# A change to a kernel

A Trainium2 kernel in raw Bass. Each change is traced through the code before it is run; then its result is given, and at the end why.

## The inputs

The reference program's inputs, by name, type and shape:

~~~text
L0_attn_x: float32 [4, 1024, 256]
L0_attn_w_qkv: float32 [6144, 256]
L0_attn_w_out: float32 [256, 2048]
L0_ffn_up_kernel: float32 [256, 1024]
L0_ffn_up_bias: float32 [1024]
L0_ffn_down_kernel: float32 [1024, 256]
L0_ffn_down_bias: float32 [256]
~~~

## The kernel

This version passes the check below. Parts that the changes do not touch are left out, as marked.

~~~python
import math
from contextlib import ExitStack
import numpy as np
import concourse.bass as bass
from concourse import mybir
F32 = mybir.dt.float32
F32R = mybir.dt.float32r
U32 = mybir.dt.uint32
ACT = mybir.ActivationFunctionType
ALU = mybir.AluOpType
AXX = mybir.AxisListType.X
BATCH, SEQ, DIM = 4, 1024, 256
HEADS, HEAD = 16, 128
FF = 1024
P = 128
TOK = BATCH * SEQ
TILES = TOK // P
BT = SEQ // P
CT = DIM // P
# ... lines 20 to 22 left out
EPS = 1e-5
HALF = SEQ // 2
PAIRS = BATCH * HEADS // 2
# ... lines 26 to 28 left out
MX_COLS = 2 * DIM * FF // P
MX_STEP = MX_COLS // (PAIRS // 2)
LN_STEP = TILES // (PAIRS // 2)
def layer(nc, d):
    with ExitStack() as ctx:
        def sb(name, shape, dt=F32):
            return ctx.enter_context(nc.sbuf_tensor(name, shape, dt))
        def sem(name):
            return ctx.enter_context(nc.semaphore(name))
        def pb(name, shape):
            return ctx.enter_context(nc.psum_tensor(name, shape, F32))
        ident = sb("ident", [P, P])
        cos = sb("cos", [P, SEQ])
        sin = sb("sin", [P, SEQ])
        seq_parts = sb("seq_parts", [P, BATCH, 2, CT, SEQ], F32R)
        x_hi, x_lo = seq_parts[:, 0, 0], seq_parts[:, 0, 1]
        w_raw = sb("w_raw", [P, CT, WCOLS])
        w_parts = sb("w_parts", [P, 2, CT, WCOLS], F32R)
        w_hi, w_lo = w_parts[:, 0], w_parts[:, 1]
        wo_raw = sb("wo_raw", [P, 2, DIM])
        wo_hi = sb("wo_hi", [P, 2, DIM], F32R)
        wo_lo = sb("wo_lo", [P, 2, DIM], F32R)
        qk_hi, qk_lo = seq_parts[:, 1], seq_parts[:, 2]
        v_hi = seq_parts[:, 3].rearrange("p a c (t n) -> p a (c t) n", n=2 * HEAD)
        v_lo = sb("v_lo", [P, 2, BT, 2 * HEAD], F32R)
        rope_a = sb("rope_a", [P, 2, HALF])
        rope_b = sb("rope_b", [P, 2, HALF])
        probs = sb("probs", [P, 4, SEQ])
        pt_hi = sb("pt_hi", [P, 2, BT, CHUNK], F32R)
        pt_lo = sb("pt_lo", [P, 2, BT, CHUNK], F32R)
        o_hi = sb("o_hi", [P, 2, CHUNK], F32R)
        o_lo = sb("o_lo", [P, 2, CHUNK], F32R)
        y = sb("y", [P, BT, DIM])
# ... lines 62 to 64 left out
        ln_x = sb("ln_x", [P, LN_STEP, DIM])
        ln_xn = sb("ln_xn", [P, LN_STEP, DIM])
        ln_hi = sb("ln_hi", [P, CT, LN_STEP * P], F32R)
        ln_lo = sb("ln_lo", [P, CT, LN_STEP * P], F32R)
        ln_mean = sb("ln_mean", [P, BT])
        ln_sq = sb("ln_sq", [P, BT])
        ln_var = sb("ln_var", [P, BT])
        ln_guess = sb("ln_guess", [P, BT])
        ln_step = sb("ln_step", [P, BT])
        ln_rstd = sb("ln_rstd", [P, BT])
        minus_half = sb("minus_half", [P, BT])
# ... lines 76 to 86 left out
        y_in = probs[:, 1:3, :].rearrange("p s (t c) -> p s t c", c=DIM)
        y_out = y[:, :, :].rearrange("p (s t) c -> p s t c", s=2)
        up_bias = sb("up_bias", [P, FT])
        down_bias = sb("down_bias", [P, DIM])
        s_ps = [pb(f"s_ps{i}", [P, SEQ]) for i in range(2)]
        turn_ps = pb("turn_ps", [P, 2, 4, P])
        t_ps = [turn_ps[:, 0], turn_ps[:, 1]]
        up_ps = [s_ps[0][:, 0:HALF], s_ps[0][:, HALF:SEQ]]
        y_ps = [s_ps[1][:, :].rearrange("p (t c) -> p t c", c=DIM),
                turn_ps[:, :, :, :].rearrange("p a b c -> p (a b c)").rearrange("p (t c) -> p t c", c=DIM)]
# ... lines 97 to 99 left out
        FIRST_BANKS = [w_ps[:, :], o_ps[:, :], s_ps[1][:, 0:512], s_ps[1][:, 512:1024], flat(t_ps[0]), flat(t_ps[1]),
                       w_ps[:, :], o_ps[:, :], flat(t_ps[0]), flat(t_ps[1])]
        const_loaded = sem("const_loaded")
        ident_loaded = sem("ident_loaded")
        x_ready = sem("x_ready")
        PARTS = {"qk0": slice(0, 256), "qk1": slice(256, 512), "v": slice(512, 768)}
        w_loaded = {k: sem(f"w_loaded_{k}") for k in PARTS}
        w_hi_ready = {k: sem(f"w_hi_{k}") for k in PARTS}
        w_lo_ready = {k: sem(f"w_lo_{k}") for k in PARTS}
        wo_loaded = [sem(f"wo_loaded{i}") for i in range(2)]
        wo_hi_ready = [sem(f"wo_hi{i}") for i in range(2)]
# ... lines 111 to 117 stand in the diff
        scores_ready = sem("scores_ready")
        max_ready = sem("max_ready")
        probs_ready = sem("probs_ready")
        pt_ready = sem("pt_ready")
        pt_hi_ready = sem("pt_hi_ready")
        pt_lo_ready = sem("pt_lo_ready")
        o_ready = sem("o_ready")
        o_hi_ready = sem("o_hi_ready")
        o_lo_ready = sem("o_lo_ready")
        inv_ready = sem("inv_ready")
        out_ready = sem("out_ready")
        y_added = sem("y_added")
# ... lines 130 to 135 stand in the diff
        ln_guess_ready = sem("ln_guess_ready")
        ln_xn_ready = sem("ln_xn_ready")
        ln_turned = sem("ln_turned")
        ln_hi_ready = sem("ln_hi_ready")
        ln_lo_ready = sem("ln_lo_ready")
        ln_stored = sem("ln_stored")
        half_ready = sem("half_ready")
        first_turned = sem("first_turned")
        first_hi = sem("first_hi")
        ln_link = sem("ln_link")
        mx_loaded = sem("mx_loaded")
# ... lines 147 to 164 left out
        GROUPS = {(3, 0): (0, "qk0", 0), (3, 1): (1, "qk0", 1), (4, 0): (2, "qk0", 2), (4, 1): (3, "v", 0),
                  (5, 0): (4, "qk0", 3), (5, 1): (5, "v", 1), (6, 0): (6, "v", 2), (6, 1): (7, "v", 3),
                  (7, 0): (8, "qk1", 0), (7, 1): (9, "qk1", 1), (0, 0): (10, "qk1", 2), (1, 0): (11, "qk1", 3)}
        FIRST_GROUPS = sorted(GROUPS.values())[:10]
# ... lines 169 to 178 left out
        def qk_number(part, n):
            return n + (4 if part == "qk1" else 0)
        def qk_slot(part, n):
            return (0 if part == "qk0" else 1), 1 - n // 2, n % 2
        PEELED = 4
        ROUNDS = PAIRS // 2
        def steps(eng, step):
            for k in range(PEELED):
                step(0, k, True, False)
            with eng.Fori(0, ROUNDS - 1) as i:
                for k in range(PEELED, PEELED + 16):
                    if k < 16:
                        step(i, k, False, False)
                    else:
                        step(i + 1, k - 16, False, False)
            for k in range(PEELED, 18):
# ... lines 195 to 200 stand in the diff
        def _(sp):
            def load_part(p, pw, part, first=False):
                if not first:
                    sp.wait_ge(w_lo_ready[part], p)
                    sp.wait_ge(w_hi_ready[part], p)
                sp.dma_start(w_raw[:, :, PARTS[part]], d["w_qkv"][pw][:, :, PARTS[part]]).then_inc(w_loaded[part], 16)
            def load_wo(p, pw, h, first=False):
                if not first:
                    sp.wait_ge(wo_lo_ready[h], p)
                    sp.wait_ge(wo_hi_ready[h], p)
                sp.dma_start(wo_raw[:, h, :], d["w_out"][pw][:, h, :]).then_inc(wo_loaded[h], 16)
            def load_x(b):
                cols = bass.ds(b * SEQ, SEQ)
                sp.dma_start(x_hi[:, :, :].bitcast(F32), d["xnt"][0][:, :, cols]).then_inc(x_ready, 16)
                sp.dma_start(x_lo[:, :, :].bitcast(F32), d["xnt"][1][:, :, cols]).then_inc(x_ready, 16)
            def load_y(b, c):
                sp.dma_start(y[:, 2 * c:2 * c + 2, :], d["x"][:, bass.ds(b * BT + 2 * c, 2), :]).then_inc(y_loaded[c], 16)
            def store_y(b, c):
                sp.wait_ge(y_added, b * 64 + 61 + c)
                sp.dma_start(d["y"][:, bass.ds(b * BT + 2 * c, 2), :], y[:, 2 * c:2 * c + 2, :]).then_inc(y_stored, 16)
            def load_ln(i):
                sp.dma_start(ln_x[:, :, :], d["x"][:, bass.ds(ln_tile(i), LN_STEP), :]).then_inc(ln_loaded, 16)
            def load_mx(i):
                sp.dma_start(mx_raw[:, :], d["mx_rows"][:, bass.ds(i * MX_STEP, MX_STEP)]).then_inc(mx_loaded, 16)
            def store_ln(i):
                sp.wait_ge(ln_lo_ready, i + 1)
                tok = bass.ds(ln_tile(i) * P, LN_STEP * P)
# ... lines 228 to 234 left out
            load_part(0, 0, "qk0", True)
            sp.dma_start(ident[:, :], d["ident"]).then_inc(ident_loaded, 16)
            load_part(0, 0, "v", True)
            for name, dst in (("cos", cos), ("sin", sin)):
                sp.dma_start(dst[:, :], d[name]).then_inc(const_loaded, 16)
            load_part(0, 0, "qk1", True)
# ... lines 241 to 244 left out
            def pair(b, j):
                p = b * PAIRS_PER_SEQ + j
                load_part(p, j, "qk0")
                load_part(p, j, "v")
                load_part(p, j, "qk1")
# ... lines 250 to 253 left out
                elif not isinstance(b, int) or j > 1:
# ... lines 255 to 285 left out
            sp.dma_start(down_bias[:, :], d["down_bias"].to_broadcast([P, DIM])).then_inc(bias_loaded, 16)
# ... lines 287 to 290 left out
            for n in range(2):
                cols = slice(n * MX_COLS // 2, (n + 1) * MX_COLS // 2)
                dst = (up_w[:, :], down_w)[n]
                sp.dma_start(dst.bitcast(F32), d["mx"][:, cols]).then_inc(mx_w_loaded[n], 16)
# ... lines 295 to 299 left out
            load_seq(2)
            sp.wait_ge(o_ready, PAIRS * 8)
            load_seq(3)
            for c in range(4):
                store_y(BATCH - 1, c)
            sp.wait_ge(y_stored, 64 * BATCH)
            with sp.Fori(0, GROUPS_FF // 2 - 1) as b:
                for n in range(2):
                    store_rows(b * 2 + n, n)
                    load_rows(b * 2 + n + 2, n)
            for n in range(2):
# ... lines 311 to 332 stand in the diff
                cols = PARTS[part]
                pool.wait_ge(w_hi_ready[part], p + 1)
                nc.gpsimd.tensor_tensor(w_lo[:, :, cols], w_raw[:, :, cols], w_hi[:, :, cols].bitcast(F32),
                                        ALU.subtract).then_inc(w_lo_ready[part], 1)
            def wo_low(p, h):
# ... lines 338 to 358 stand in the diff
                k8 = k % 8
                more = not (last and k >= 8)
                p = i * 2 + k // 8
                if k8 == 0 and more:
                    w_low(p + 1, "qk0")
                    w_low(p + 1, "v")
                if k8 == 3:
                    wo_low(p, 1)
                if k8 == 4 and more:
                    w_low(p + 1, "qk1")
# ... lines 369 to 379 stand in the diff
                for n in range(2):
                    pool.wait_ge(y_in_loaded[n], (b + 1) * 16)
                    for t in range(GT):
                        ins = nc.gpsimd.tensor_tensor(y_in[:, n, t], y_in[:, n, t], down_bias[:, :], ALU.add)
                    ins.then_inc(y_biased, 1)
        @block.scalar
        def _(act):
            def w_high(p, part, first=False):
                cols = PARTS[part]
                act.wait_ge(w_loaded[part], (p + 1) * 16)
                if not first:
                    act.wait_ge(proj_ready, p * 12 - (0 if part == "qk1" else 4))
                nc.scalar.activation(w_hi[:, :, cols], w_raw[:, :, cols], ACT.Copy).then_inc(w_hi_ready[part], 1)
            def wo_high(p, h, first=False):
                act.wait_ge(wo_loaded[h], (p + 1) * 16)
                if not first:
                    act.wait_ge(out_ready, p * 8 - (4 if h == 0 else 0))
                nc.scalar.activation(wo_hi[:, h, :], wo_raw[:, h, :], ACT.Copy).then_inc(wo_hi_ready[h], 1)
            def take_group(p, place, part, n, parity, bank, first=False):
                act.wait_ge(proj_ready, p * 12 + place + 1)
                if part == "v":
                    nc.scalar.activation(v_hi[:, parity, 2 * n:2 * n + 2, :], bank.rearrange("p (a b) -> p a b", a=2),
# ... lines 402 to 408 stand in the diff
                h = HEAD // 2
                nc.scalar.activation(a, bank, ACT.Copy, scale=scale)
                nc.scalar.activation(b[0:h], bank[h:P], ACT.Copy, scale=scale)
                nc.scalar.activation(b[h:P], bank[0:h], ACT.Copy, scale=scale).then_inc(rope_in, 1)
            def exponentials(t, k2):
                act.wait_ge(max_ready, t + 1)
                col = k2 % 16
                nc.scalar.activation(probs[:, k2 % 4, :], s_ps[k2 % 2][:, :], ACT.Exp, bias=neg_max[:, col:col + 1],
                                     accum_out=row_sum[:, col:col + 1]).then_inc(probs_ready, 1)
            def high_tile(t, k2):
                for h in range(2):
                    act.wait_ge(pt_ready, t * 2 + h + 1)
                    nc.scalar.activation(pt_hi[:, (k2 // 2) % 2, 4 * h:4 * h + 4, (k2 % 2) * P:(k2 % 2 + 1) * P],
                                         t_ps[h][:, :, :], ACT.Copy).then_inc(pt_hi_ready, 1)
# ... lines 423 to 443 stand in the diff
                take_group(0, place, part, n, 0, bank, True)
            exponentials(0, 0)
            exponentials(1, 1)
            def step(i, k, first, last):
                c = i * 16 + k
                t = c * 2
                p = i * 2 + k // 8
                more = not (last and k >= 8)
                tail = last and k >= 16
                if k % 8 == 0 and more and not tail:
                    w_high(p + 1, "qk0")
# ... lines 455 to 457 left out
                if k % 8 == 4 and more:
                    w_high(p + 1, "qk1")
                if k % 8 == 6 and more:
                    wo_high(p + 1, 0)
                g = None if tail or (first and k == 0) else group_at(k - 1, 1, last)
                if g:
                    take_group(i * 2 + g[3], *g[:3], g[3] % 2, w_ps[:, :])
                if (k - 1, 1) == LN_SLOT:
                    act.wait_ge(ln_turned, i + 1)
                    nc.scalar.activation(ln_hi[:, :, :], w_ps[:, :].rearrange("p (a b) -> p a b", a=CT),
                                         ACT.Copy).then_inc(ln_hi_ready, 1)
                if (k - 1, 1) == MX_SLOT:
                    act.wait_ge(mx_turned_ready, i + 1)
                    nc.scalar.activation(mx_turned[:, :], w_ps[:, 0:MX_STEP], ACT.Copy).then_inc(mx_copied, 1)
# ... lines 472 to 478 stand in the diff
                    if not (last and k == 15):
                        exponentials(t + 2, 2 * k + 2)
                    high_tile(t + 1, 2 * k + 1)
                    if not (last and k == 15):
                        exponentials(t + 3, 2 * k + 3)
                if not (first and k == 0) and not (last and k == 17):
                    high_out(c - 1, (k - 1) % 2)
                if k == 14:
                    act.wait_ge(ln_stored, (i + 1) * 32)
                    act.wait_ge(mx_stored, (i + 1) * 16)
            steps(act, step)
            def gelu(g, f, first):
# ... lines 491 to 493 left out
                nc.scalar.activation(g_full[:, f % 2, :], up_ps[f % 2], ACT.Gelu_apprx_tanh,
                                     bias=up_bias[:, f:f + 1]).then_inc(gelu_ready, 1)
# ... lines 496 to 502 left out
        def _(dve):
            def v_low(p, n, parity, bank):
                dve.wait_ge(v_hi_ready, p * 4 + n + 1)
                hi = v_hi[:, parity, 2 * n:2 * n + 2, :]
                nc.vector.tensor_tensor(v_lo[:, parity, 2 * n:2 * n + 2, :], bank.rearrange("p (a b) -> p a b", a=2),
                                        hi.bitcast(F32), ALU.subtract).then_inc(v_lo_ready, 1)
            def row_max(t, k2):
                dve.wait_ge(scores_ready, t + 1)
                nc.vector.tensor_reduce(neg_max[:, k2 % 16:k2 % 16 + 1], s_ps[k2 % 2][:, :], AXX, ALU.max,
                                        negate=True).then_inc(max_ready, 1)
            def low_tile(t, k2):
                for h in range(2):
                    dve.wait_ge(pt_hi_ready, t * 2 + h + 1)
                    at = (slice(None), (k2 // 2) % 2, slice(4 * h, 4 * h + 4), slice((k2 % 2) * P, (k2 % 2 + 1) * P))
                    nc.vector.tensor_tensor(pt_lo[at], t_ps[h][:, :, :], pt_hi[at].bitcast(F32),
                                            ALU.subtract).then_inc(pt_lo_ready, 1)
            def invert(c, k2):
                dve.wait_ge(probs_ready, c * 2 + 2)
                at = slice(k2 % 16, k2 % 16 + 2)
                nc.vector.reciprocal(inv_sum[:, at], row_sum[:, at]).then_inc(inv_ready, 1)
            def low_out(c, slot):
                dve.wait_ge(o_hi_ready, c + 1)
                nc.vector.tensor_tensor(o_lo[:, slot, :], o_ps[:, 0:CHUNK], o_hi[:, slot, :].bitcast(F32),
                                        ALU.subtract).then_inc(o_lo_ready, 1)
            def add_out(c, k, b):
                dve.wait_ge(out_ready, c + 1)
                dve.wait_ge(inv_ready, c + 1)
                dve.wait_ge(y_loaded[k % 4], (b + 1) * 16)
                for n in range(2):
                    col = (2 * k + n) % 16
                    rows = y[:, 2 * (k % 4) + n, :]
# ... lines 534 to 561 stand in the diff
            blocks = lambda a: a[:, :].rearrange("p (a b) -> p a b", b=BLOCK)
            wide = lambda a: a[:, :].rearrange("p (a o) -> p a o", o=1).to_broadcast([P, MX_STEP // BLOCK, BLOCK])
            MX_OWN = 17
            def quantise(i, part):
                def link(n, ins):
                    ins.then_inc(mx_link, 1)
                    dve.wait_ge(mx_link, i * MX_OWN + n)
                at_least = lambda mid: nc.vector.scalar_tensor_tensor(
                    mx_q[:, :], mx_abs[:, :], mid, mx_q[:, :], ALU.is_ge, ALU.add)
                if part == 0:
                    dve.wait_ge(mx_loaded, (i + 1) * 16)
                    link(1, nc.vector.tensor_scalar(mx_abs[:, :].bitcast(U32), mx_raw[:, :].bitcast(U32), 0x7FFFFFFF,
                                                    None, ALU.bitwise_and))
                    link(2, nc.vector.tensor_reduce(mx_amax[:, :], blocks(mx_abs), AXX, ALU.max))
                if part == 1:
# ... lines 577 to 579 left out
                    link(5, nc.vector.tensor_scalar(mx_half[:, :], mx_amax[:, :], 0.125, None, ALU.mult))
                    link(6, nc.vector.reciprocal(mx_inv[:, :], mx_amax[:, :]))
                    link(7, nc.vector.tensor_scalar(mx_inv[:, :], mx_inv[:, :], 4.0, None, ALU.mult))
                if part == 2:
                    link(8, nc.vector.tensor_tensor(blocks(mx_abs), blocks(mx_abs), wide(mx_inv), ALU.mult))
                    link(9, nc.vector.tensor_scalar(mx_q[:, :], mx_abs[:, :], 5.0, 2.0, ALU.is_ge, ALU.mult))
# ... lines 586 to 588 left out
                if part == 4:
                    link(12, nc.vector.tensor_scalar(mx_q[:, :], mx_q[:, :], 2.0, None, ALU.mult))
                    link(13, at_least(1.75))
                if part == 5:
                    link(14, at_least(1.25))
                    link(15, at_least(0.75))
                if part == 6:
                    nc.vector.tensor_scalar(mx_raw[:, :].bitcast(U32), mx_raw[:, :].bitcast(U32), 0x80000000, None,
                                            ALU.bitwise_and)
                    link(16, at_least(0.25))
                if part == 7:
# ... lines 600 to 622 stand in the diff
                c = i * 16 + k
                t = c * 2
                tail = last and k >= 16
                has_out = not (first and k < 2)
                g = None if tail or (first and k == 0) else group_at(k - 1, 1, last)
                if g and g[1] == "v":
                    v_low(i * 2 + g[3], g[2], g[3] % 2, w_ps[:, :])
                if (k - 1, 1) == LN_SLOT:
                    dve.wait_ge(ln_hi_ready, i + 1)
                    nc.vector.tensor_tensor(ln_lo[:, :, :], w_ps[:, :].rearrange("p (a b) -> p a b", a=CT),
                                            ln_hi[:, :, :].bitcast(F32), ALU.subtract).then_inc(ln_lo_ready, 1)
                if not tail:
                    low_tile(t, 2 * k)
# ... lines 636 to 644 stand in the diff
                    g = group_at(k, 0, last)
                    if g and g[1] == "v":
                        v_low(i * 2 + g[3], g[2], g[3] % 2, w_ps[:, :])
                    if not (last and k == 15):
                        row_max(t + 3, 2 * k + 3)
                if has_out:
                    add_out(c - 2, (k - 2) % 16, (i // 4) if k >= 2 else ((i - 1) // 4))
                if not tail:
                    low_tile(t + 1, 2 * k + 1)
                if not (first and k == 0) and not (last and k == 17):
# ... lines 655 to 661 stand in the diff
            def split_gelu(g, f, first):
                dve.wait_ge(gelu_ready, g * FT + f + 1)
                if not (first and f < 4):
                    dve.wait_ge(down_ready, g * FT + f - 3)
                nc.vector.tensor_copy(g_hi[:, f % 4, :], g_full[:, f % 2, :]).then_inc(g_hi_ready, 1)
                dve.wait_ge(g_hi_ready, g * FT + f + 1)
                nc.vector.tensor_tensor(g_lo[:, f % 4, :], g_full[:, f % 2, :], g_hi[:, f % 4, :].bitcast(F32),
                                        ALU.subtract).then_inc(g_lo_ready, 1)
            def sum_rows(g, n, h, rounds):
                if h == 0:
                    dve.wait_ge(y_stored, 64 * BATCH)
# ... lines 673 to 676 left out
                rows = slice(2 * h, 2 * h + 2)
                nc.vector.tensor_tensor(y_out[:, n, rows], y_ps[n][:, rows], y_in[:, n, rows], ALU.add).then_inc(rows_ready, 1)
# ... lines 679 to 693 left out
        def _(pe):
            def chain(out, terms, inc=None):
                for n, (w, m) in enumerate(terms):
                    ins = nc.tensor.matmul(out, w, m, start=(n == 0), stop=(n == len(terms) - 1))
                if inc is not None:
                    ins.then_inc(inc, 1)
            def project(part, n, bank):
                if part == "v":
                    cols = PARTS["v"]
                    for t in range(2):
                        tok = slice((2 * n + t) * P, (2 * n + t + 1) * P)
                        chain(bank[:, t * 256:(t + 1) * 256],
                              [term for c in range(CT) for term in
                               ((x_hi[:, c, tok], w_hi[:, c, cols]), (x_hi[:, c, tok], w_lo[:, c, cols]),
                                (x_lo[:, c, tok], w_hi[:, c, cols]))],
# ... lines 709 to 712 left out
                cols, tok = slice(col, col + HEAD), slice(half * HALF, (half + 1) * HALF)
                chain(bank, [term for c in range(CT) for term in
                             ((w_hi[:, c, cols], x_hi[:, c, tok]), (w_hi[:, c, cols], x_lo[:, c, tok]),
                              (w_lo[:, c, cols], x_hi[:, c, tok]))], proj_ready)
            def bank_free(i, k, slot, first, last):
                before = [(k, s) for s in range(slot)][::-1] + [(k - n, s) for n in (1, 2) for s in (2, 1, 0)]
                for kk, s in before:
# ... lines 720 to 731 left out
                    if g:
# ... lines 733 to 735 left out
                        else:
                            pe.wait_ge(rope_in, p * 8 + qk_number(g[1], g[2]) + 1)
                        return
            def scores(k2, p, tile_ready):
                head = (k2 // 8) % 2
                if tile_ready:
                    pe.wait_ge(qk_ready, p * 8 + 4 * (head + 1))
                tile = (k2 % 8) * P
                q_hi, q_lo = qk_hi[:, head, 0, tile:tile + P], qk_lo[:, head, 0, tile:tile + P]
                for h in range(2):
                    keys = slice(h * HALF, (h + 1) * HALF)
                    k_hi, k_lo = qk_hi[:, head, 1, keys], qk_lo[:, head, 1, keys]
                    chain(s_ps[k2 % 2][:, keys], ((q_hi, k_hi), (q_hi, k_lo), (q_lo, k_hi)),
                          scores_ready if h == 1 else None)
            def turn(t, k2, first):
                pe.wait_ge(probs_ready, t + 1)
                for h in range(2):
                    if not first:
                        pe.wait_ge(pt_lo_ready, t * 2 + h - 1)
                    for j in range(4):
                        kt = 4 * h + j
                        ins = nc.tensor.transpose(t_ps[h][:, j, :], probs[:, k2 % 4, kt * P:(kt + 1) * P], ident[:, :])
                    ins.then_inc(pt_ready, 1)
            def values(c, k, p, first):
# ... lines 760 to 765 left out
                cols = slice(head * HEAD, (head + 1) * HEAD)
                chain(o_ps[:, 0:CHUNK],
                      [term for kt in range(BT) for term in
                       ((v_hi[:, parity, kt, cols], pt_hi[:, slot, kt, :]), (v_hi[:, parity, kt, cols], pt_lo[:, slot, kt, :]),
                        (v_lo[:, parity, kt, cols], pt_hi[:, slot, kt, :]))], o_ready)
            def output(c, k, p):
# ... lines 772 to 775 left out
                for n in range(2):
                    rows = slice(n * P, (n + 1) * P)
                    chain(w_ps[:, n * DIM:(n + 1) * DIM],
                          ((o_hi[:, slot, rows], wo_hi[:, head, :]), (o_hi[:, slot, rows], wo_lo[:, head, :]),
                           (o_lo[:, slot, rows], wo_hi[:, head, :])), out_ready if n == 1 else None)
            down_blocks = down_w.rearrange("p (m f n) -> p m f n", m=CT, f=FT)
            seq_cols = seq_parts[:, :, :, :, :].rearrange("p b h c s -> p (b h c s)")
            def up(b, n, f):
                if isinstance(b, int) and b == 0 and n == 0 and f < 2:
                    if f == 0:
                        pe.wait_ge(mx_w_loaded[0], 16)
                        pe.wait_ge(x_ready, (BATCH + 1) * 32)
                else:
                    pe.wait_ge(gelu_ready, b * 2 * FT + n * FT + f - 1)
                for m in range(2 * CT):
                    c, part = m // 2, m % 2
                    block_at = (2 * f + c) * P
                    at = b * (2 * CT * SEQ) + ((part * CT + c) * SEQ + n * HALF)
                    ins = nc.tensor.matmul(up_ps[f % 2], up_w[:, block_at:block_at + P], seq_cols[:, bass.ds(at, HALF)],
                                           start=(m == 0), stop=(m == 2 * CT - 1))
                ins.then_inc(up_ready, 1)
            def down(b, n, f):
                pe.wait_ge(g_lo_ready, (b * 2 + n) * FT + f + 1)
                if f == 0 and not (isinstance(b, int) and b == 0):
                    pe.wait_ge(rows_ready, (b * 2 + n - 1) * 2)
                for t in range(GT):
                    for m, part in enumerate((g_hi, g_lo)):
                        ins = nc.tensor.matmul(y_ps[n][:, t, :], part[:, f % 4, t * P:(t + 1) * P], down_blocks[:, :, f, :],
                                               start=(f == 0 and m == 0 and t % 2 == 0),
# ... lines 805 to 820 stand in the diff
                        pe.wait_ge(v_lo_ready, old_n + 1)
# ... lines 822 to 828 stand in the diff
                c = i * 16 + k
                t = c * 2
                tail = last and k >= 16
                def next_scores(n):
# ... lines 833 to 843 stand in the diff
                        ins.then_inc(ln_turned, 1)
                        return
                    if (k, n) == MX_SLOT:
                        bank_free(i, k, 2 * n, first, last)
                        pe.wait_ge(mx_ready, i + 1)
                        for m in range(MX_STEP // P):
                            ins = nc.tensor.transpose(w_ps[:, m * P:(m + 1) * P], mx_q[:, m * P:(m + 1) * P], ident[:, :])
                        ins.then_inc(mx_turned_ready, 1)
                        return
                    g = group_at(k, n, last)
                    if not g:
                        return
                    place, part, num, ahead = g
                    if first and k == 0:
                        pe.wait_ge(rope_in, 6)
# ... lines 859 to 863 left out
                    if place == 0 and ahead == 2:
                        pe.wait_ge(x_ready, ((i + 1) // 4 + 1) * 32)
# ... lines 866 to 882 left out
            def group(b, n, final):
                for f in range(FT):
                    if f < FT - 2:
                        up(b, n, f + 2)
                    elif n == 0:
                        up(b, 1, f + 2 - FT)
                    elif not final:
# ... lines 890 to 902 left out
def _rope_tables():
    inv = (np.float32(1.0) / np.power(np.float32(10000.0), np.arange(0, HEAD, 2, dtype=np.float32) / np.float32(HEAD))).astype(np.float32)
    angle = (np.arange(SEQ, dtype=np.float32)[None, :] * inv[:, None]).astype(np.float32)
    cos, sin = np.cos(angle.astype(np.float64)), np.sin(angle.astype(np.float64))
    return np.concatenate([cos, cos]).astype(np.float32), np.concatenate([-sin, sin]).astype(np.float32)
def build(nc, ins, outs):
    d = dict(ins)
    d["xnt"] = nc.dram_tensor("xnt_parts", [2, P, CT, TOK], F32, kind="Internal").ap()
    d["mx"] = nc.dram_tensor("mx_blocks", [P, MX_COLS], F32, kind="Internal").ap()
    d["y"] = nc.dram_tensor("x_plus_attention", [P, TILES, DIM], F32, kind="Internal").ap()
    d["out"] = outs["out"].rearrange("(t p) c -> p t c", p=P)
    d["x"] = ins["x"].rearrange("(t p) c -> p t c", p=P)
    layer(nc, d)
def kernel(L0_attn_x, L0_attn_w_qkv, L0_attn_w_out, L0_ffn_up_kernel, L0_ffn_up_bias, L0_ffn_down_kernel, L0_ffn_down_bias):
# ... lines 917 to 919 left out
    cos, sin = _rope_tables()
    w = np.asarray(L0_attn_w_qkv).reshape(3, HEADS // 2, 2, HEAD, CT, P)
    cols = [w[0, :, 0], w[1, :, 0], w[0, :, 1], w[1, :, 1], w[2, :, 0], w[2, :, 1]]
    w_qkv = np.concatenate(cols, axis=1).transpose(0, 3, 2, 1)
    w_out = np.asarray(L0_attn_w_out).reshape(DIM, HEADS // 2, 2, HEAD).transpose(1, 3, 2, 0)
    arrays = {
        "x": A(np.asarray(L0_attn_x).reshape(TOK, DIM)),
        "w_qkv": A(w_qkv),
        "w_out": A(w_out),
        "mx_rows": A(np.concatenate([
            np.asarray(L0_ffn_up_kernel).T.reshape(FT, P, DIM).transpose(1, 0, 2).reshape(P, FT * DIM),
            np.asarray(L0_ffn_down_kernel).T.reshape(CT, P, FF).transpose(1, 0, 2).reshape(P, CT * FF)], axis=1)),
        "up_bias": A(np.asarray(L0_ffn_up_bias).reshape(FT, P).T),
        "down_bias": A(np.asarray(L0_ffn_down_bias).reshape(1, DIM)),
        "cos": cos, "sin": sin, "ident": np.eye(P, dtype=np.float32),
    }
    nc = bacc.Bacc("TRN2", target_bir_lowering=False, num_devices=1)
    ins = {n: nc.dram_tensor(f"in_{n}", a.shape, mybir.dt.from_np(a.dtype), kind="ExternalInput").ap() for n, a in arrays.items()}
    outs = {"out": nc.dram_tensor("out_dram", (TOK, DIM), F32, kind="ExternalOutput").ap()}
    build(nc, ins, outs)
    r = run_bass_kernel_spmd(nc, [{f"in_{n}": a for n, a in arrays.items()}], core_ids=[0])
    return r.results[0]["out_dram"].reshape(BATCH, SEQ, DIM)
~~~

## The check

Each version is built for the chip and then run in the instruction-level simulator with its race detector on. The run must end, and the outputs must be finite and agree with the reference within bounds. A version can fail by a data race, a semaphore race, a deadlock, NaN or inf, wrong values, a read of memory that it has not written, or a refusal by the build. The simulator fills memory that was never written with NaN and refuses most reads of bytes that still belong to an earlier tile. The race detector takes semaphore waits and drains, with what follows from them, as order. Queue order serves between TensorE's matmuls and transposes, except in the row-tile case below; on another engine it does not order a compute instruction's write after an earlier compute instruction's read, whatever the distance. It also counts as data races, when nothing orders them, two engines on one PSUM bank and 32-partition quadrant, reads included; two matmuls from different row tiles of one tiling mode into one bank and quadrant; and two Pool instructions in which different Q7 cores both read or both write the same 16 partitions, the cores being counted from each operand's start partition. A wait on an engine's compute instruction covers its earlier compute instructions. Most reads of SBUF or PSUM bytes last written under another tensor's name are refused, padding included.

## Change 1, to the kernel above

~~~diff
--- before.py
+++ after.py
@@ -111,7 +111,9 @@
         wo_lo_ready = [sem(f"wo_lo{i}") for i in range(2)]
         proj_ready = sem("proj_ready")
         rope_in = sem("rope_in")
-        rope_step = sem("rope_step")
+        rope_step = {"pool": sem("rope_step"), "dve": sem("rope_step_dve")}
+        first_keys_pool = sem("first_keys_pool")
+        first_qk_dve = sem("first_qk_dve")
         qk_ready = sem("qk_ready")
         v_hi_ready = sem("v_hi_ready")
         v_lo_ready = sem("v_lo_ready")
@@ -130,6 +132,7 @@
         y_loaded = [sem(f"y_loaded{c}") for c in range(4)]
         y_stored = sem("y_stored")
         ln_loaded = sem("ln_loaded")
+        ln_sum_ready = sem("ln_sum_ready")
         ln_mean_ready = sem("ln_mean_ready")
         ln_sq_ready = sem("ln_sq_ready")
         ln_var_ready = sem("ln_var_ready")
@@ -195,6 +198,8 @@
                 step(ROUNDS - 1, k, False, True)
         GROUPS_FF = TOK // HALF
         GT = HALF // P
+        FIRST_HALVES = (slice(0, BT // 2), slice(BT // 2, BT))
+        LN_COLS = slice(0, LN_STEP)
         def ln_tile(i):
             return (i * LN_STEP + BT) % TILES
         @block.sync
@@ -311,22 +316,22 @@
                 store_rows(GROUPS_FF - 2 + n, n)
             for n in range(2):
                 sp.wait_ge(out_stored[n], 16 * (GROUPS_FF // 2))
-        def rotate(eng, engine, p, part, n):
+        def rotate(eng, engine, p, part, n, name, before):
             m = qk_number(part, n)
-            g = p * 8 + m
             head, kind, half = qk_slot(part, n)
             cols = slice(half * HALF, (half + 1) * HALF)
             a, b = rope_a[:, m % 2, :], rope_b[:, m % 2, :]
             hi, lo = qk_hi[:, head, kind, cols], qk_lo[:, head, kind, cols]
-            eng.wait_ge(rope_in, g + 1)
-            engine.tensor_tensor(a, a, cos[:, cols], ALU.mult).then_inc(rope_step, 1)
-            engine.tensor_tensor(b, b, sin[:, cols], ALU.mult).then_inc(rope_step, 1)
-            eng.wait_ge(rope_step, g * 4 + 2)
-            engine.tensor_tensor(hi, a, b, ALU.add).then_inc(rope_step, 1)
-            eng.wait_ge(rope_step, g * 4 + 3)
-            engine.tensor_tensor(a, a, b, ALU.add).then_inc(rope_step, 1)
-            eng.wait_ge(rope_step, g * 4 + 4)
-            engine.tensor_tensor(lo, a, hi.bitcast(F32), ALU.subtract).then_inc(qk_ready, 1)
+            own = rope_step[name]
+            eng.wait_ge(rope_in, p * 8 + m + 1)
+            engine.tensor_tensor(a, a, cos[:, cols], ALU.mult).then_inc(own, 1)
+            engine.tensor_tensor(b, b, sin[:, cols], ALU.mult).then_inc(own, 1)
+            eng.wait_ge(own, before * 4 + 2)
+            engine.tensor_tensor(hi, a, b, ALU.add).then_inc(own, 1)
+            eng.wait_ge(own, before * 4 + 3)
+            engine.tensor_tensor(a, a, b, ALU.add).then_inc(own, 1)
+            eng.wait_ge(own, before * 4 + 4)
+            return engine.tensor_tensor(lo, a, hi.bitcast(F32), ALU.subtract)
         @block.gpsimd
         def _(pool):
             def w_low(p, part):
@@ -338,21 +343,23 @@
                 pool.wait_ge(wo_hi_ready[h], p + 1)
                 nc.gpsimd.tensor_tensor(wo_lo[:, h, :], wo_raw[:, h, :], wo_hi[:, h, :].bitcast(F32),
                                         ALU.subtract).then_inc(wo_lo_ready[h], 1)
-            def guess(n, tiles):
+            def guess(n, at):
                 pool.wait_ge(ln_var_ready, n + 1)
-                nc.gpsimd.tensor_tensor(ln_guess[:, 0:tiles], ln_var[:, 0:tiles], minus_half[:, 0:tiles],
-                                        ALU.pow).then_inc(ln_guess_ready, 1)
+                nc.gpsimd.tensor_tensor(ln_guess[:, at], ln_var[:, at], minus_half[:, at], ALU.pow).then_inc(ln_guess_ready, 1)
             nc.gpsimd.memset(minus_half[:, :], -0.5).then_inc(half_ready, 1)
             pool.wait_ge(half_ready, 1)
+            guess(0, FIRST_HALVES[0])
             w_low(0, "qk0")
-            guess(0, BT)
+            guess(1, FIRST_HALVES[1])
             w_low(0, "v")
             w_low(0, "qk1")
             wo_low(0, 0)
             pool.wait_ge(const_loaded, 32)
-            pool.wait_ge(qk_ready, 4)
-            rotate(pool, nc.gpsimd, 0, "qk1", 0)
-            rotate(pool, nc.gpsimd, 0, "qk1", 1)
+            rotate(pool, nc.gpsimd, 0, "qk0", 1, "pool", 0).then_inc(first_keys_pool, 1)
+            pool.wait_ge(first_qk_dve, 2)
+            rotate(pool, nc.gpsimd, 0, "qk0", 3, "pool", 1).then_inc(qk_ready, 4)
+            for n in range(2):
+                rotate(pool, nc.gpsimd, 0, "qk1", n, "pool", n + 2).then_inc(qk_ready, 1)
             def step(i, k, first, last):
                 if k >= 16:
                     return
@@ -369,11 +376,12 @@
                 if k8 == 6 and more:
                     wo_low(p + 1, 0)
                 if k == 1:
-                    guess(i + 1, LN_STEP)
+                    guess(i + 2, LN_COLS)
                 for slot in (0, 1):
                     g = group_at(k, slot, last)
                     if g and g[1] != "v":
-                        rotate(pool, nc.gpsimd, i * 2 + g[3], g[1], g[2])
+                        p = i * 2 + g[3]
+                        rotate(pool, nc.gpsimd, p, g[1], g[2], "pool", p * 8 + qk_number(g[1], g[2]) - 2).then_inc(qk_ready, 1)
             steps(pool, step)
             pool.wait_ge(bias_loaded, 32)
             with pool.Fori(0, GROUPS_FF // 2) as b:
@@ -402,7 +410,11 @@
                                          ACT.Copy).then_inc(v_hi_ready, 1)
                     return
                 m = qk_number(part, n)
-                if not (first and m < 2):
+                if first and m in (2, 4):
+                    act.wait_ge(first_qk_dve, m // 2)
+                elif first and m == 3:
+                    act.wait_ge(first_keys_pool, 1)
+                elif not (first and m < 2):
                     act.wait_ge(qk_ready, p * 8 + m - 1)
                 scale = SCALE if n // 2 == 1 else 1.0
                 a, b = rope_a[:, m % 2, :], rope_b[:, m % 2, :]
@@ -423,21 +435,21 @@
             def high_out(c, slot):
                 act.wait_ge(o_ready, c + 1)
                 nc.scalar.activation(o_hi[:, slot, :], o_ps[:, 0:CHUNK], ACT.Copy).then_inc(o_hi_ready, 1)
-            def squares(n, x, tiles, before):
+            def squares(n, x, at):
                 act.wait_ge(ln_mean_ready, n + 1)
-                for t in range(tiles):
-                    ins = nc.scalar.activation(ln_xn[:, t % LN_STEP, :], x[:, t, :], ACT.Square, bias=ln_mean[:, t:t + 1],
-                                               accum_out=ln_sq[:, t:t + 1])
-                    ins.then_inc(ln_sq_ready, 1)
-                    if t + LN_STEP < tiles:
-                        act.wait_ge(ln_sq_ready, before + t + 1)
+                for t in range(at.start, at.stop):
+                    if t >= LN_STEP:
+                        act.wait_ge(ln_sq_ready, t - LN_STEP + 1)
+                    nc.scalar.activation(ln_xn[:, t % LN_STEP, :], x[:, t, :], ACT.Square, bias=ln_mean[:, t:t + 1],
+                                         accum_out=ln_sq[:, t:t + 1]).then_inc(ln_sq_ready, 1)
+            squares(0, y, FIRST_HALVES[0])
             w_high(0, "qk0", True)
-            squares(0, y, BT, 0)
+            squares(1, y, FIRST_HALVES[1])
             w_high(0, "v", True)
             for n in range(4):
                 act.wait_ge(first_turned, n + 1)
-                nc.scalar.activation(x_hi[:, n // 2, (n % 2) * HALF:(n % 2 + 1) * HALF],
-                                     s_ps[n // 2][:, (n % 2) * HALF:(n % 2 + 1) * HALF], ACT.Copy).then_inc(first_hi, 1)
+                c, cols = n % 2, slice((n // 2) * HALF, (n // 2 + 1) * HALF)
+                nc.scalar.activation(x_hi[:, c, cols], s_ps[c][:, cols], ACT.Copy).then_inc(first_hi, 1)
             w_high(0, "qk1", True)
             wo_high(0, 0, True)
             for (place, part, n), bank in zip(FIRST_GROUPS, FIRST_BANKS):
@@ -472,7 +484,7 @@
                 if not tail:
                     high_tile(t, 2 * k)
                     if k == 1:
-                        squares(i + 1, ln_x, LN_STEP, 0)
+                        squares(i + 2, ln_x, LN_COLS)
                     g = group_at(k, 0, last)
                     if g:
                         take_group(i * 2 + g[3], *g[:3], g[3] % 2, w_ps[:, :])
@@ -534,28 +546,26 @@
                     last = nc.vector.scalar_tensor_tensor(rows, w_ps[:, n * DIM:(n + 1) * DIM], inv_sum[:, col:col + 1],
                                                           rows, ALU.mult, ALU.add)
                 last.then_inc(y_added, 1)
-            LN_OWN = 5
-            def mean(n, x, tiles):
-                nc.vector.tensor_reduce(ln_mean[:, 0:tiles], x, AXX, ALU.add).then_inc(ln_link, 1)
-                dve.wait_ge(ln_link, n * LN_OWN + 1)
-                nc.vector.tensor_scalar(ln_mean[:, 0:tiles], ln_mean[:, 0:tiles], -1.0 / DIM, None,
-                                        ALU.mult).then_inc(ln_mean_ready, 1)
-            def variance(n, tiles, squares_before):
-                dve.wait_ge(ln_sq_ready, squares_before + tiles)
-                nc.vector.tensor_scalar(ln_var[:, 0:tiles], ln_sq[:, 0:tiles], 1.0 / DIM, EPS, ALU.mult,
+            LN_OWN = 4
+            def mean(n, x, at):
+                nc.vector.tensor_reduce(ln_mean[:, at], x[:, at, :], AXX, ALU.add).then_inc(ln_sum_ready, 1)
+                dve.wait_ge(ln_sum_ready, n + 1)
+                nc.vector.tensor_scalar(ln_mean[:, at], ln_mean[:, at], -1.0 / DIM, None, ALU.mult).then_inc(ln_mean_ready, 1)
+            def variance(at, squares_before):
+                dve.wait_ge(ln_sq_ready, squares_before + at.stop - at.start)
+                nc.vector.tensor_scalar(ln_var[:, at], ln_sq[:, at], 1.0 / DIM, EPS, ALU.mult,
                                         ALU.add).then_inc(ln_var_ready, 1)
-            def normalise(n, x, out, tiles):
-                at = slice(0, tiles)
+            def normalise(n, x, out, at):
                 dve.wait_ge(ln_guess_ready, n + 1)
                 nc.vector.tensor_tensor(ln_step[:, at], ln_guess[:, at], ln_guess[:, at], ALU.mult).then_inc(ln_link, 1)
+                dve.wait_ge(ln_link, n * LN_OWN + 1)
+                nc.vector.tensor_tensor(ln_step[:, at], ln_step[:, at], ln_var[:, at], ALU.mult).then_inc(ln_link, 1)
                 dve.wait_ge(ln_link, n * LN_OWN + 2)
-                nc.vector.tensor_tensor(ln_step[:, at], ln_step[:, at], ln_var[:, at], ALU.mult).then_inc(ln_link, 1)
+                nc.vector.tensor_scalar(ln_step[:, at], ln_step[:, at], -0.5, 1.5, ALU.mult, ALU.add).then_inc(ln_link, 1)
                 dve.wait_ge(ln_link, n * LN_OWN + 3)
-                nc.vector.tensor_scalar(ln_step[:, at], ln_step[:, at], -0.5, 1.5, ALU.mult, ALU.add).then_inc(ln_link, 1)
+                nc.vector.tensor_tensor(ln_rstd[:, at], ln_guess[:, at], ln_step[:, at], ALU.mult).then_inc(ln_link, 1)
                 dve.wait_ge(ln_link, n * LN_OWN + 4)
-                nc.vector.tensor_tensor(ln_rstd[:, at], ln_guess[:, at], ln_step[:, at], ALU.mult).then_inc(ln_link, 1)
-                dve.wait_ge(ln_link, n * LN_OWN + 5)
-                for t in range(tiles):
+                for t in range(at.start, at.stop):
                     last = nc.vector.tensor_scalar(out[:, t, :], x[:, t, :], ln_mean[:, t:t + 1], ln_rstd[:, t:t + 1],
                                                    ALU.add, ALU.mult)
                 last.then_inc(ln_xn_ready, 1)
@@ -600,23 +610,27 @@
                     link(17, nc.vector.tensor_tensor(blocks(mx_q), blocks(mx_q), wide(mx_half), ALU.mult))
                     nc.vector.tensor_tensor(mx_q[:, :].bitcast(U32), mx_raw[:, :].bitcast(U32), mx_q[:, :].bitcast(U32),
                                             ALU.bitwise_or).then_inc(mx_ready, 1)
-            for c in range(4):
-                dve.wait_ge(y_loaded[c], 16)
             xn_first = probs[:, 0:2, :].rearrange("p a (b c) -> p (a b) c", c=DIM)
-            mean(0, y[:, :, :], BT)
-            variance(0, BT, 0)
-            normalise(0, y, xn_first, BT)
+            for h, at in enumerate(FIRST_HALVES):
+                dve.wait_ge(y_loaded[2 * h], 16)
+                dve.wait_ge(y_loaded[2 * h + 1], 16)
+                mean(h, y, at)
+            variance(FIRST_HALVES[0], 0)
+            normalise(0, y, xn_first, FIRST_HALVES[0])
+            variance(FIRST_HALVES[1], BT // 2)
+            normalise(1, y, xn_first, FIRST_HALVES[1])
             for n in range(4):
                 dve.wait_ge(first_hi, n + 1)
-                cols = slice((n % 2) * HALF, (n % 2 + 1) * HALF)
-                nc.vector.tensor_tensor(x_lo[:, n // 2, cols], s_ps[n // 2][:, cols], x_hi[:, n // 2, cols].bitcast(F32),
+                c, cols = n % 2, slice((n // 2) * HALF, (n // 2 + 1) * HALF)
+                nc.vector.tensor_tensor(x_lo[:, c, cols], s_ps[c][:, cols], x_hi[:, c, cols].bitcast(F32),
                                         ALU.subtract).then_inc(x_ready, 8)
             dve.wait_ge(const_loaded, 32)
-            for (place, part, n), bank in zip(FIRST_GROUPS, FIRST_BANKS):
+            rotate(dve, nc.vector, 0, "qk0", 0, "dve", 0).then_inc(first_qk_dve, 1)
+            v_low(0, 0, 0, FIRST_BANKS[3])
+            rotate(dve, nc.vector, 0, "qk0", 2, "dve", 1).then_inc(first_qk_dve, 1)
+            for (place, part, n), bank in list(zip(FIRST_GROUPS, FIRST_BANKS))[4:]:
                 if part == "v":
                     v_low(0, n, 0, bank)
-                if part == "qk0":
-                    rotate(dve, nc.vector, 0, "qk0", n)
             row_max(0, 0)
             row_max(1, 1)
             def step(i, k, first, last):
@@ -636,9 +650,9 @@
                     if not (last and k == 15):
                         row_max(t + 2, 2 * k + 2)
                 if k == 1:
-                    variance(i + 1, LN_STEP, i * LN_STEP + BT)
+                    variance(LN_COLS, i * LN_STEP + BT)
                 if k == 2:
-                    normalise(i + 1, ln_x, ln_xn, LN_STEP)
+                    normalise(i + 2, ln_x, ln_xn, LN_COLS)
                 if has_out:
                     invert(c - 2, 2 * k - 4)
                 if not tail:
@@ -655,7 +669,7 @@
                     low_out(c - 1, (k - 1) % 2)
                 if k == 0:
                     dve.wait_ge(ln_loaded, (i + 1) * 16)
-                    mean(i + 1, ln_x[:, :, :], LN_STEP)
+                    mean(i + 2, ln_x, LN_COLS)
                 if k in MX_PARTS:
                     quantise(i, MX_PARTS.index(k))
             steps(dve, step)
@@ -805,16 +819,18 @@
                                            stop=(f == FT - 1 and m == 1 and t % 2 == 1))
                 ins.then_inc(down_ready, 1)
             pe.wait_ge(ident_loaded, 16)
-            pe.wait_ge(ln_xn_ready, 1)
             xn_first = probs[:, 0:2, :].rearrange("p a (b c) -> p (a b) c", c=DIM)
-            for n in range(4):
-                for j in range(4):
-                    ins = nc.tensor.transpose(s_ps[n // 2][:, (n % 2) * HALF + j * P:(n % 2) * HALF + (j + 1) * P],
-                                              xn_first[:, (n % 2) * 4 + j, (n // 2) * P:(n // 2 + 1) * P], ident[:, :])
-                ins.then_inc(first_turned, 1)
-            pe.wait_ge(x_ready, 32)
+            for h in range(2):
+                pe.wait_ge(ln_xn_ready, h + 1)
+                for c in range(CT):
+                    for j in range(4):
+                        at = h * HALF + j * P
+                        ins = nc.tensor.transpose(s_ps[c][:, at:at + P], xn_first[:, h * 4 + j, c * P:(c + 1) * P], ident[:, :])
+                    ins.then_inc(first_turned, 1)
             for m, ((place, part, n), bank) in enumerate(zip(FIRST_GROUPS, FIRST_BANKS)):
                 pe.wait_ge(w_lo_ready[part], 1)
+                if m < 2:
+                    pe.wait_ge(x_ready, 16 * (m + 1))
                 if m >= 6:
                     _, old_part, old_n = FIRST_GROUPS[m - 6 if m < 8 else m - 4]
                     if old_part == "v":
@@ -822,7 +838,9 @@
                     else:
                         pe.wait_ge(rope_in, qk_number(old_part, old_n) + 1)
                 project(part, n, bank)
-            scores(0, 0, True)
+            pe.wait_ge(first_qk_dve, 2)
+            pe.wait_ge(first_keys_pool, 1)
+            scores(0, 0, False)
             pe.wait_ge(v_lo_ready, 1)
             scores(1, 0, False)
             def step(i, k, first, last):
@@ -833,11 +851,11 @@
                     if last and k == 15:
                         return
                     k2 = 2 * k + 2 + n
-                    scores(k2, i * 2 + k2 // 16, k2 % 8 == 0)
+                    scores(k2, i * 2 + k2 // 16, k2 % 8 == 0 or (first and k2 == 4))
                 def slot(n):
                     if (k, n) == LN_SLOT:
                         bank_free(i, k, 2 * n, first, last)
-                        pe.wait_ge(ln_xn_ready, i + 2)
+                        pe.wait_ge(ln_xn_ready, i + 3)
                         for m in range(CT * LN_STEP):
                             ins = nc.tensor.transpose(w_ps[:, m * P:(m + 1) * P],
                                                       ln_xn[:, m % LN_STEP, (m // LN_STEP) * P:(m // LN_STEP + 1) * P], ident[:, :])
~~~

### Trace

1. The hunks, in order.
 - Semaphores: `rope_step` becomes a pair, for Pool and DVE. `first_keys_pool`, `first_qk_dve` and `ln_sum_ready` are new.
 - `FIRST_HALVES` (tiles 0:4 and 4:8) and `LN_COLS` (0:2, since LN_STEP = 32 // 16 = 2).
 - `rotate`: own step semaphore, `before` count, and the caller attaches the last increment.
 - Pool: `guess` by column slice; first rotations now m = 1, 3, 4, 5; loop counts `m + 8p - 2`.
 - ACT: `take_group` waits, `squares` by half, first x copies in half-major order.
 - DVE: `mean`, `variance`, `normalise` by slice; LN_OWN 5 becomes 4; first rotations m = 0 and 2 only.
 - PE: transposes by half, projection waits on `x_ready` 16 and 32, `scores(0)` waits, an extra wait at k2 = 4, and `ln_xn_ready, i + 3`.

2. Pool step counts. Each rotation increments `own` four times (a, b, hi, a). Pool's order is m=1 (before 0), 3 (1), 4 (2), 5 (3). The loop then gives p=0 m=6: 6-2=4, m=7: 5, and p=1 m=0: 8-2=6. The sequence has no gap; a middle value, p=16 m=0, is 126, which is 128 rotations less DVE's two. DVE has before 0 and 1 on its own semaphore. Every wait therefore asks for exactly its own rotation's increments, and only one engine increments each name.

3. Is a rope slot overwritten while a rotation still reads it? Slots are `m % 2`. ACT m=2 waits `first_qk_dve` 1, which is DVE's m=0 (slot 0). m=3 waits `first_keys_pool` 1, Pool's m=1 (slot 1). m=4 waits `first_qk_dve` 2, DVE's m=2. m=5 falls to `qk_ready, p * 8 + m - 1` = 4, met only by Pool's `then_inc(qk_ready, 4)` on m=3. Loop m=6 asks 5, which is Pool's m=4; m=7 asks 6. All slot owners match.

4. Can `qk_ready` be met by other increments? Only Pool increments it now. The 4 comes after `pool.wait_ge(first_qk_dve, 2)`, so reaching 4 also covers DVE's two writes to `qk_hi`/`qk_lo`. Later totals are p*8+m+1, as the remaining waits require.

5. Deadlock in the first groups? ACT order is m=0, 1, 2, v0, m=3, v1, v2, v3, m=4, m=5. DVE is rotate 0, v_low 0, rotate 2, v1, v2, v3.
 ACT m=2 needs rotate 0, which needs `rope_in` 1. v_low 0 needs v0's ACT copy, which follows m=2. Rotate 2 needs `rope_in` 3. ACT m=3 needs Pool m=1, `rope_in` 2. Pool m=3 needs DVE 2 and `rope_in` 4. Each dependence points backwards.
 PE's bank waits: m=6 asks rope_in 1, m=7 asks 2, m=8 takes group 4 (qk0, 3) and asks 4, m=9 takes group 5 (v, 1) and asks v_lo_ready 2. None needs a later group.

6. Deadlock in the LayerNorm start? Pool puts `w_low(0, "qk0")` between `guess(0)` and `guess(1)`. It needs `w_high(0, "qk0")`, which ACT issues after `squares(0)`, needing only mean 0. `guess(1)` needs variance 1, which DVE runs after `normalise(0)`, needing guess 0; its squares come after that w_high on ACT. PE's half 1 then follows. The chain is acyclic.

7. LayerNorm counts. `mean`: n = 0, 1, then i+2, with `ln_sum_ready` and `ln_mean_ready` at n+1. Variance i brings `ln_var_ready` to i+3, which `guess(i + 2, ...)` asks. `ln_link` has four increments per `normalise`, waits n*4+1 to +4, LN_OWN 4; mean's former increment moved to `ln_sum_ready`. `ln_xn_ready` is 2 after the start and i+3 after loop pass i, as PE asks. `ln_sq_ready` is 8 after the start; pass i waits 2i+10, last pass i=15 waits 40 = 8+32.

8. Does `squares` overwrite `ln_xn` unordered? For t=2..7 the wait is t-1, i.e. t-2 has finished: the previous writer of that slot. In the loop t=0, 1 take no wait, but `ln_mean_ready` 3 comes after DVE's `variance(FIRST_HALVES[1], BT // 2)` waited for 8, so t=6 and 7 are covered. Later passes are tied by `ln_hi_ready`, which DVE waits for at LN_SLOT; that follows PE's read of `ln_xn`.

9. Do the DVE statistics have write-after-read cover? The check does not take DVE queue order here, and the Trainium skill's VectorE page says the drain does not make same-engine dependences safe. The two halves use disjoint columns. Pass 0 rewrites `ln_mean[0:2]`, read by `normalise(0)` and ACT. ACT is covered by the ln_sq wait; `normalise` by `ln_xn_ready` to PE, `first_turned` to ACT, `first_hi` back to DVE. The same chain covers `ln_rstd`. `ln_var` and `ln_step` readers end before link +4. Within `normalise`, the scaled mean is ordered through ACT's square, and `ln_var` through Pool's guess.

10. The half-major start. y chunks 0 and 1 hold tiles 0:4, matching `y_loaded[2 * h]` and the next. PE's increments are (h, c) = (0,0), (0,1), (1,0), (1,1), equal to ACT's and DVE's c = n % 2, half n // 2. x_ready 16 covers half 0 of both c; group 0 is qk0 n=0 with half 0. Group 1 is half 1 and waits 32. Each half of `s_ps[c]` is 512 fp32, one 2 KiB bank, so PE's half 1 writes avoid the banks ACT and DVE read. DVE lags ACT by a `first_hi`, on distinct banks. PE reaches `s_ps[1]` in group 2 after 32, all readers done. Half 1 of `probs` is written in slot 1 while PE reads slot 0: disjoint.

11. Does `scores(0, 0, False)` read an unwritten operand? `qk_slot` gives n=0, 1 as key halves and n=2, 3 as query halves. Tiles 0 to 3 need keys from DVE m=0 and Pool m=1, and queries from DVE m=2; PE waits `first_qk_dve` 2 and `first_keys_pool` 1. Tile 4 is the first in query half 1: k2 = 2k+2+n = 4 at k=1, n=0, inside the peeled steps with `first`, so it waits qk_ready 4. For `scores(1)` in `s_ps[1]`, DVE m=2 implies rope_in 3, and `v_lo_ready` 1 frees the other bank.

12. Could turns meet undrained banks now that PE no longer waits qk_ready 4 first? `turn` waits `probs_ready`; ACT's exponentials follow every first `take_group`, and `row_max` follows every v_low on DVE. Both readers are covered without the removed wait.

13. Legality: Vector rotations use SBUF operands starting at partition 0, so no quadrant mismatch arises. Pool touches SBUF only. The SP waits for `load_ln` reuse are left out. `store_ln` waits `ln_lo_ready`, whose count is unchanged, but the reuse line itself is not printed and carries no finding.

14. No printed count or access fails. The riskiest new access is `scores` at k2 = 4 reading query half 1, closed by `k2 % 8 == 0 or (first and k2 == 4)` with Pool's `then_inc(qk_ready, 4)`. The forecast is a pass, with the unprinted SP waits as the residual doubt.

Verdict before the run: it passes the check (chance of passing: 87 in 100).

### Result

The version passed the check.

## Why change 1 passed

A near version deadlocked:

~~~text
DeadlockException: Deadlock detected!
simulate(): machine quiescent with 55 timeline(s) still parked — deadlock:
  core 0 I-1215: parked on SemWait { wait: SyncWait { sync_type: semaphore, id: 145, ant_name: Some("ln_mean_ready"), wait_mode: sem_ge_imm, wait_value: Some(2), wait_reg: None }, receive_overhead_ns: 4 }
  core 0 I-2516: parked on SemWait { wait: SyncWait { sync_type: semaphore, id: 157, ant_name: Some("ln_link"), wait_mode: sem_ge_imm, wait_value: Some(6), wait_reg: None }, receive_overhead_ns: 7 }
[cut]
~~~

From that version to this one:

~~~diff
--- before.py
+++ after.py
@@ -133,4 +133,5 @@
         y_stored = sem("y_stored")
         ln_loaded = sem("ln_loaded")
+        ln_sum_ready = sem("ln_sum_ready")
         ln_mean_ready = sem("ln_mean_ready")
         ln_sq_ready = sem("ln_sq_ready")
@@ -546,8 +547,8 @@
                                                           rows, ALU.mult, ALU.add)
                 last.then_inc(y_added, 1)
-            LN_OWN = 5
+            LN_OWN = 4
             def mean(n, x, at):
-                nc.vector.tensor_reduce(ln_mean[:, at], x[:, at, :], AXX, ALU.add).then_inc(ln_link, 1)
-                dve.wait_ge(ln_link, n * LN_OWN + 1)
+                nc.vector.tensor_reduce(ln_mean[:, at], x[:, at, :], AXX, ALU.add).then_inc(ln_sum_ready, 1)
+                dve.wait_ge(ln_sum_ready, n + 1)
                 nc.vector.tensor_scalar(ln_mean[:, at], ln_mean[:, at], -1.0 / DIM, None, ALU.mult).then_inc(ln_mean_ready, 1)
             def variance(at, squares_before):
@@ -558,11 +559,11 @@
                 dve.wait_ge(ln_guess_ready, n + 1)
                 nc.vector.tensor_tensor(ln_step[:, at], ln_guess[:, at], ln_guess[:, at], ALU.mult).then_inc(ln_link, 1)
+                dve.wait_ge(ln_link, n * LN_OWN + 1)
+                nc.vector.tensor_tensor(ln_step[:, at], ln_step[:, at], ln_var[:, at], ALU.mult).then_inc(ln_link, 1)
                 dve.wait_ge(ln_link, n * LN_OWN + 2)
-                nc.vector.tensor_tensor(ln_step[:, at], ln_step[:, at], ln_var[:, at], ALU.mult).then_inc(ln_link, 1)
+                nc.vector.tensor_scalar(ln_step[:, at], ln_step[:, at], -0.5, 1.5, ALU.mult, ALU.add).then_inc(ln_link, 1)
                 dve.wait_ge(ln_link, n * LN_OWN + 3)
-                nc.vector.tensor_scalar(ln_step[:, at], ln_step[:, at], -0.5, 1.5, ALU.mult, ALU.add).then_inc(ln_link, 1)
+                nc.vector.tensor_tensor(ln_rstd[:, at], ln_guess[:, at], ln_step[:, at], ALU.mult).then_inc(ln_link, 1)
                 dve.wait_ge(ln_link, n * LN_OWN + 4)
-                nc.vector.tensor_tensor(ln_rstd[:, at], ln_guess[:, at], ln_step[:, at], ALU.mult).then_inc(ln_link, 1)
-                dve.wait_ge(ln_link, n * LN_OWN + 5)
                 for t in range(at.start, at.stop):
                     last = nc.vector.tensor_scalar(out[:, t, :], x[:, t, :], ln_mean[:, t:t + 1], ln_rstd[:, t:t + 1],
~~~

The start is the place most easily broken. The loop `for h, at in enumerate(FIRST_HALVES)` runs `mean(0)` and `mean(1)` back to back, before `normalise(0)`. A count shared by the two functions would therefore have to follow an issue order that no longer alternates them.

The near version shared `ln_link` with `LN_OWN = 5`. There `mean(1)` waited for 1*5 + 1 = 6. Only the two reduces had incremented it, so it stood at 2. The four increments of `normalise(0)` came later on the same DVE queue, behind that wait. The message shows this: I-2516 is parked on `ln_link` at 6. I-1215, parked on `ln_mean_ready` at 2, is likely the wait of `squares(1, ...)`.

In this version `mean` increments and waits on `ln_sum_ready` at n + 1, so `mean(1)` asks 2 and its own reduce supplies the second increment. `ln_link` then counts only the four increments of each `normalise`, and `LN_OWN = 4` fits.

In the earlier passing kernel each `mean` came after the previous `normalise`, so the shared count of five held. The deciding rule comes from the code: a queue cannot reach an increment placed behind its own wait. The message confirms it.

On a chip. No chip run of this version is shown, and a pass in the simulator leaves that open.

The trace in hindsight. The forecast was right. Step 7 decided it: "mean's former increment moved to `ln_sum_ready`", with waits at n+1 and four `ln_link` increments per `normalise`. It did not say that `mean(1)` precedes `normalise(0)`, which is why the move is needed.

Step 9 is too wide in "does not make same-engine dependences safe"; the VectorE page says this of read-after-write. The remaining recounted numbers hold, among them 126, 40, the `rope_in` waits of 1, 2 and 4, and k2 = 4 at k = 1.

Step 13 left the doubt over reuse of `ln_x` on unprinted SP waits; the pass settles it for the simulator.

To carry over. When a change reorders calls that share one counting semaphore on one engine, recount each wait in the new issue order and check that every increment it needs is issued before it on that queue.
